# First version of a hand-synchronised adaLN transformer block (causal attention with split-bf16 scores, top-p expert FFN), including its static step planner and the five engine programs

A Trainium2 kernel in raw Bass, reviewed for correctness before it was run.

## The reference

~~~python
import numpy as np
import jax
import jax.numpy as jnp
def _softmax(x, axis=-1):
    return jax.nn.softmax(x, axis=axis)
def _gelu(x):
    return jax.nn.gelu(x, approximate=True)
def _silu(x):
    return jax.nn.silu(x)
def _sigmoid(x):
    return jax.nn.sigmoid(x)
def _layernorm(x, axis=-1, eps=1e-05):
    m = jnp.mean(x, axis=axis, keepdims=True)
    v = jnp.var(x, axis=axis, keepdims=True)
    return (x - m) / jnp.sqrt(v + eps)
def _scatter_add(tgt, idx, src, axis=0):
    return tgt.at[idx].add(src)
def _segment_sum(src, seg, n):
    return jax.ops.segment_sum(src, seg, n)
kernel_name = 'mk_adaln_d1_jaxref_r8_b3495e'
def setup_inputs(seed: int=0):
    np.random.seed(seed)
    _w = jnp.asarray
    def _L0_attn_setup():
        import jax, jax.numpy as jnp
        import numpy as np
        NUM_GROUPS = 8
        key = jax.random.key(seed)
        k1, k2, k3, k4 = jax.random.split(key, 4)
        B, S, D = (1, 512, 128)
        hidden_states = jax.random.normal(k1, (B, S, D), dtype=jnp.float32)
        Wq = jax.random.normal(k2, (D, D), dtype=jnp.float32) * D ** (-0.5)
        Wk = jax.random.normal(k3, (D, D), dtype=jnp.float32) * D ** (-0.5)
        Wv = jax.random.normal(k4, (D, D), dtype=jnp.float32) * D ** (-0.5)
        return {'hidden_states': hidden_states, 'Wq': Wq, 'Wk': Wk, 'Wv': Wv}
    _L0_attn_in = _L0_attn_setup()
    def _L0_ffn_setup():
        import jax, jax.numpy as jnp
        import numpy as np
        TOP_P = 0.3
        key = jax.random.key(seed)
        k1, k2, k3, k4 = jax.random.split(key, 4)
        B, S, D, H, E = (4, 512, 128, 128, 8)
        x = jax.random.normal(k1, (B, S, D), dtype=jnp.float32)
        gate_W = jax.random.normal(k2, (E, D), dtype=jnp.float32) / np.float32(np.sqrt(D))
        expert_W = jax.random.normal(k3, (E, H, D), dtype=jnp.float32) / np.float32(np.sqrt(D))
        out_W = jax.random.normal(k4, (D, H), dtype=jnp.float32) / np.float32(np.sqrt(H))
        return {'x': x, 'gate_W': gate_W, 'expert_W': expert_W, 'out_W': out_W}
    _L0_ffn_in = _L0_ffn_setup()
    _L0_c = _w((lambda *s: np.random.randn(*s).astype(np.float32) * 0.05)(1, 128))
    _L0_wmod = _w((lambda *s: np.random.randn(*s).astype(np.float32) * 0.05)(128, 6 * 128) * 128 ** (-0.5))
    _d = {'L0_attn_hidden_states': _L0_attn_in['hidden_states'], 'L0_attn_Wq': _L0_attn_in['Wq'], 'L0_attn_Wk': _L0_attn_in['Wk'], 'L0_attn_Wv': _L0_attn_in['Wv'], 'L0_ffn_gate_W': _L0_ffn_in['gate_W'], 'L0_ffn_expert_W': _L0_ffn_in['expert_W'], 'L0_ffn_out_W': _L0_ffn_in['out_W'], 'L0_c': _L0_c, 'L0_wmod': _L0_wmod}
    _x0 = _d['L0_attn_hidden_states']
    _d['L0_attn_hidden_states'] = jax.random.normal(jax.random.fold_in(jax.random.key(seed), 1), (1, 2048, 128), dtype=_x0.dtype)
    del _x0
    return _d
def reference(L0_attn_hidden_states, L0_attn_Wq, L0_attn_Wk, L0_attn_Wv, L0_ffn_gate_W, L0_ffn_expert_W, L0_ffn_out_W, L0_c, L0_wmod):
    def _L0_attn_ref(hidden_states, Wq, Wk, Wv):
        import jax, jax.numpy as jnp
        import numpy as np
        NUM_GROUPS = 8
        B, S, D = hidden_states.shape
        H = NUM_GROUPS
        hd = D // H
        scale = hd ** 0.5
        q = (hidden_states @ Wq.T).reshape(B, S, H, hd).transpose(0, 2, 1, 3)
        k = (hidden_states @ Wk.T).reshape(B, S, H, hd).transpose(0, 2, 1, 3)
        v = (hidden_states @ Wv.T).reshape(B, S, H, hd).transpose(0, 2, 1, 3)
        scores = jnp.einsum('bhqd,bhkd->bhqk', q, k) / scale
        causal = jnp.tril(jnp.ones((S, S), dtype=bool))
        scores = jnp.where(causal[None, None], scores, jnp.float32(-jnp.inf))
        probs = jax.nn.softmax(scores, axis=-1)
        context = jnp.einsum('bhqk,bhkd->bhqd', probs, v)
        context = context.transpose(0, 2, 1, 3).reshape(B, S, D)
        return context
    def _L0_ffn_ref(x, gate_W, expert_W, out_W):
        import jax, jax.numpy as jnp
        import numpy as np
        TOP_P = 0.3
        B, S, D = x.shape
        E = gate_W.shape[0]
        N = B * S
        p = jax.nn.softmax(jnp.einsum('bsd,ed->bse', x, gate_W), axis=-1).reshape(N, E)
        tpi = (p > TOP_P).astype(jnp.int32)
        cnt = jnp.sum(tpi[:, :, None] == jnp.arange(E)[None, None, :], axis=1)
        scale = cnt.astype(x.dtype) * p
        x2 = x.reshape(N, D)
        h = jnp.einsum('nd,ehd->neh', x2, expert_W)
        final = jnp.einsum('neh,ne->nh', h, scale)
        out = jnp.einsum('nh,dh->nd', final, out_W).reshape(B, S, D)
        return out
    x = L0_attn_hidden_states
    mod = (_silu(L0_c) @ L0_wmod).reshape(L0_c.shape[0], 6, 1, -1)
    sa, ca, ga, sb, cb, gb = (mod[:, 0], mod[:, 1], mod[:, 2], mod[:, 3], mod[:, 4], mod[:, 5])
    ga = (2 * (ga >= 0) - 1) * jnp.maximum(jnp.abs(ga), 0.25)
    gb = (2 * (gb >= 0) - 1) * jnp.maximum(jnp.abs(gb), 0.25)
    h = _layernorm(x, axis=-1) * (1 + ca) + sa
    x = x + ga * _L0_attn_ref(h, L0_attn_Wq, L0_attn_Wk, L0_attn_Wv)
    h = _layernorm(x, axis=-1) * (1 + cb) + sb
    x = x + gb * _L0_ffn_ref(h, L0_ffn_gate_W, L0_ffn_expert_W, L0_ffn_out_W)
    return x
_drawn_inputs = setup_inputs
def setup_inputs(seed=0):
    import zlib
    import numpy as np
    out = dict(_drawn_inputs(seed))
    spreads = {}
    factors = {}
    for name, (base, spread) in spreads.items():
        noise = np.random.default_rng([zlib.crc32(name.encode()), seed]).standard_normal(out[name].shape)
        drawn = base * np.exp(spread * noise) if base else spread * noise
        out[name] = jnp.asarray(drawn.astype(out[name].dtype))
    for name, factor in factors.items():
        out[name] = (out[name] * factor).astype(out[name].dtype)
    return out
~~~

## The kernel

A first version; none has passed the check yet.

The kernel runs the whole block on one core. A static plan orders the steps, and every engine walks the same list, using a three-bank PSUM ring for ScalarE and a two-slot ring for VectorE. Scores keep near-fp32 accuracy by stacking three bf16 pieces of q and k along the contraction axis, with two extra rows that subtract the row maximum inside the same matmul. Row maxima for later items and preparation of later token groups are spread between the score batches so that TensorE stays busy. The attention gate is folded into Wv and the FFN gate into a fused expert/output weight, and only experts 0 and 1 are computed because the count vector is zero elsewhere.

~~~python
from contextlib import ExitStack
import concourse.bass as bass
from concourse import mybir
F32 = mybir.dt.float32
BF16 = mybir.dt.bfloat16
ALU = mybir.AluOpType
ACT = mybir.ActivationFunctionType
AX = mybir.AxisListType
P = 128
S, D = 2048, 128
NH = 8
HD = D // NH
NE = 8
TOP_P = 0.3
EPS = 1e-5
GATE_FLOOR = 0.25
NT = S // P
TG = 4
GROUP = TG * P
NG = S // GROUP
HALF = 4
NI = 2 * NG
VW = 32
MAIN = 3 * HD
SCORE_SCALE = HD ** -0.5
MASKED = -(2.0 ** 100)
ACT_RING, VEC_RING = 3, 2
PROB_BUFS = 4
PV_LAG = 2
BANK = 512
IN_ACT_RING = {"weights", "ffn_weights", "norm_t", "values", "max_t", "scores", "norm2_t", "logits"}
IN_VEC_RING = {"modulation", "expert_out", "project", "maxima", "context_t", "ffn"}
def item_batches():
    return [(n, j) for n in range(NI) for j in range(TG * (n // 2) + TG)]
def plan():
    steps = [("stats", 0), ("weights",), ("modulation",), ("normalize", 0), ("norm_t", 0), ("project", 0),
             ("ffn_weights",), ("expert_out",), ("values", 0)]
    batches = item_batches()
    first = {}
    for b, (n, j) in enumerate(batches):
        first.setdefault(n, b)
    units = []
    for n in range(NI):
        g = n // 2
        units.append([("maxima", n, i, e, c) for i in range(TG) for e in range(HALF // 2) for c in range(g + 1)])
    def prepare(g):
        return [[("stats", g)], [("normalize", g), ("norm_t", g)], [("project", g), ("values", g)]]
    lead = 3
    due = {n: max(0, first[n] - lead) for n in range(NI)}
    queue = []
    extra = {b: [] for b in range(len(batches) + 16)}
    steps += units[0] + [("max_sum", 0), ("max_t", 0)]
    at = {1: 0, 2: max(0, first[2] - 2), 3: max(0, first[4] - 8)}
    for g in range(1, NG):
        for k, s in enumerate(prepare(g)):
            extra[at[g] + k] += s
    todo = [(n, u) for n in range(1, NI) for u in units[n]]
    done = 0
    needed = {n: sum(len(units[m]) for m in range(1, n + 1)) for n in range(1, NI)}
    owed = 0.0
    pending = []
    for b, (n, j) in enumerate(batches):
        for s in extra[b]:
            steps.append(s)
        rate = max([(needed[m] - done) / max(1, due[m] - b) for m in range(1, NI) if needed[m] > done] or [0])
        owed += rate
        take = []
        while owed >= 1 - 1e-9 and done < len(todo):
            m, u = todo[done]
            take.append(u)
            done += 1
            owed -= 1
            if done == needed[m]:
                take += [("max_sum", m), ("max_t", m)]
        k = (len(take) + 1) // 2
        steps += [("scores", b, 0), ("scores", b, 1)] + take[:k] + [("scores", b, 2), ("scores", b, 3)] + take[k:]
        steps += [s for s in pending if s[0] <= b and steps.extend(s[1])] and []
        pending = [s for s in pending if s[0] > b]
        if b >= PV_LAG:
            steps.append(("probs_v", b - PV_LAG))
            m, jj = batches[b - PV_LAG]
            if jj == TG * (m // 2) + TG - 1:
                pending += finish(m, b)
    for b in range(len(batches) - PV_LAG, len(batches)):
        steps.append(("probs_v", b))
    pending += finish(NI - 1, len(batches))
    for s in sorted(pending, key=lambda s: s[0]):
        steps += s[1]
    return steps
def finish(n, b):
    out = [(b, [("context", n)]), (b + 1, [("context_t", n)])]
    if n % 2:
        g = n // 2
        out += [(b + 1, [("stats2", g)]), (b + 2, [("normalize2", g), ("norm2_t", g)]), (b + 3, [("logits", g)]),
                (b + 4, [("gate", g)]), (b + 5, [("ffn", g)])]
    return out
def block_kernel(nc, x_in, wq_in, wk_in, wv_in, gate_w_in, expert_w_in, out_w_in, c_in, wmod_in, out):
    steps = plan()
    batches = item_batches()
    last_batch = {n: b for b, (n, _) in enumerate(batches)}
    act_slot = {s: k for k, s in enumerate([s for s in steps if s[0] in IN_ACT_RING])}
    vec_slot = {s: k for k, s in enumerate([s for s in steps if s[0] in IN_VEC_RING])}
    diagonal = [b for b, (n, j) in enumerate(batches) if j >= TG * (n // 2)]
    def first_query(b):
        n, j = batches[b]
        return max(0, j - TG * (n // 2)) * P
    def masks_until(b):
        return sum(1 for d in diagonal if d <= b)
    with ExitStack() as ctx:
        def sb(name, shape, dt):
            return ctx.enter_context(nc.sbuf_tensor(name, shape, dt))
        def sem(name):
            return ctx.enter_context(nc.semaphore(name))
        act_ps = ctx.enter_context(nc.psum_tensor("act_ps", [P, ACT_RING, BANK], F32))
        vec_ps = ctx.enter_context(nc.psum_tensor("vec_ps", [P, VEC_RING, 2, BANK], F32))
        ctx_ps = ctx.enter_context(nc.psum_tensor("ctx_ps", [P, BANK], F32))
        x_sb = sb("x_sb", [P, NT, D], F32)
        w_sb = sb("w_sb", [P, 4, D], F32)
        w_t = sb("w_t", [P, 3, D], F32)
        wv_gated = sb("wv_gated", [P, D], F32)
        out_w_t = sb("out_w_t", [P, D], F32)
        gate_w = sb("gate_w", [NE, D], F32)
        gate_w_t = sb("gate_w_t", [P, NE], F32)
        expert_w = sb("expert_w", [P, 2, D], F32)
        ffn_w = sb("ffn_w", [P, 2, D], F32)
        c_col = sb("c_col", [P, 1], F32)
        silu = sb("silu", [P, 4], F32)
        silu_wide = sb("silu_wide", [P, P], F32)
        wmod = sb("wmod", [P, 6, D], F32)
        mod_col = sb("mod_col", [P, 4], F32)
        gates = sb("gates", [P, 2, D], F32)
        gate_raw = sb("gate_raw", [P, 2, D], F32)
        gate_sign = sb("gate_sign", [P, 2, D], F32)
        gate_size = sb("gate_size", [P, 2, D], F32)
        ident = sb("ident", [P, P], F32)
        ident_bf = sb("ident_bf", [P, P], BF16)
        mask = sb("mask", [P, P], BF16)
        ones = sb("ones", [P, P], F32)
        ones_row = sb("ones_row", [2, S], BF16)
        half_neg = sb("half_neg", [P, TG], F32)
        bn = sb("bn", [P, TG, 6], F32)
        mean_var = sb("mean_var", [P, 2, TG, 2], F32)
        var_eps = sb("var_eps", [P, 2, TG], F32)
        rstd = sb("rstd", [P, 2, TG], F32)
        normed = sb("normed", [P, 2, TG, D], F32)
        h_t = sb("h_t", [P, S], F32)
        piece = [sb(f"piece{k}", [P, 2, S], BF16) for k in range(3)]
        left = sb("left", [P, 2, 2, GROUP], F32)
        q_stack = sb("q_stack", [P, NH, S], BF16)
        k_stack = sb("k_stack", [P, NH, S], BF16)
        v_aug = sb("v_aug", [P, NT, NH, VW], F32)
        part_max = sb("part_max", [P, 2, TG, 2, 2, NG], F32)
        neg_max = sb("neg_max", [P, TG * HALF], F32)
        max_piece = sb("max_piece", [P, 2, TG, 2, 2, 2], BF16)
        max_row = sb("max_row", [8, 2, GROUP], BF16)
        probs = sb("probs", [P, PROB_BUFS, HALF, GROUP], F32)
        ctx_t = sb("ctx_t", [P, 2, GROUP], F32)
        ctx_norm = sb("ctx_norm", [P, TG, HALF * HD], F32)
        sum_inv = sb("sum_inv", [P, TG, HALF], F32)
        h2_t = sb("h2_t", [P, GROUP], F32)
        logits = sb("logits", [P, TG, NE], F32)
        top = sb("top", [P, TG], F32)
        shifted = sb("shifted", [P, TG, NE], F32)
        gate_e = sb("gate_e", [P, TG, NE], F32)
        gate_sum = sb("gate_sum", [P, TG], F32)
        gate_inv = sb("gate_inv", [P, TG], F32)
        gate_p = sb("gate_p", [P, TG, NE], F32)
        flags = sb("flags", [P, TG, NE], F32)
        count = sb("count", [P, TG, 2], F32)
        expert_scale = sb("expert_scale", [P, TG, 2], F32)
        ffn_part = sb("ffn_part", [P, TG, D], F32)
        result = sb("result", [P, 2, TG, D], F32)
        scratch = nc.dram_tensor("piece_scratch", (3, 2, D, S), BF16, kind="Internal").ap()
        x_in_sem = [sem(f"x_in{g}") for g in range(NG)]
        w_in = sem("w_in")
        mod_in = sem("mod_in")
        expert_in = sem("expert_in")
        const_ready = sem("const_ready")
        ones_in = sem("ones_in")
        act_filled = sem("act_filled")
        act_drained = sem("act_drained")
        vec_filled = sem("vec_filled")
        vec_drained = sem("vec_drained")
        vec_order = sem("vec_order")
        exp_c = sem("exp_c")
        silu_ready = sem("silu_ready")
        gates_ready = sem("gates_ready")
        wv_ready = sem("wv_ready")
        var_ready = sem("var_ready")
        rstd_ready = sem("rstd_ready")
        pool_order = sem("pool_order")
        norm_ready = sem("norm_ready")
        piece_ready = [sem(f"piece_ready{k}") for k in range(3)]
        stored = [sem(f"stored{g}") for g in range(NG)]
        stored_lo = [sem(f"stored_lo{g}") for g in range(NG)]
        main_in = [sem(f"main_in{g}") for g in range(NG)]
        rest_in = [sem(f"rest_in{g}") for g in range(NG)]
        max_ready = sem("max_ready")
        max_in = [sem(f"max_in{n}") for n in range(NI)]
        masked = sem("masked")
        pv_done = sem("pv_done")
        ctx_copied = sem("ctx_copied")
        shift_ready = sem("shift_ready")
        gate_exp = sem("gate_exp")
        out_stored = sem("out_stored")
        CONSTS = dict(ident=2, ident_bf=4, mask=6, ones=7, half_neg=8, ones_row=9, v_zero=10, v_one=11)
        N_MAIN = 2 * 3 * 2
        N_REST = 2 * (3 + 4)
        norms = [s for s in steps if s[0] in ("stats", "stats2")]
        norm_no = {s: k for k, s in enumerate(norms)}
        main_rows = [(0, 0), (0, 1), (1, 0)]
        rest_rows = {0: [(1, 1), (0, 2), (2, 0)], 1: [(1, 1), (0, 2), (2, 0), (1, 2)]}
        main_at = {0: 0, 1: 64}
        rest_at = {0: MAIN + 2, 1: 0}
        stack_rows = {0: 2 * MAIN + 2, 1: 64 + MAIN + 2}
        x_tiles = x_in.rearrange("b (t p) d -> p (b t) d", p=P)
        out_tiles = out.rearrange("b (t p) d -> p (b t) d", p=P)
        block = ctx.enter_context(nc.Block())
        @block.sync
        def _(sp):
            sp.dma_start(x_sb[:, 0:TG, :], x_tiles[:, 0:TG, :]).then_inc(x_in_sem[0], 16)
            sp.dma_start(c_col[:, :], c_in.rearrange("a d -> d a")).then_inc(mod_in, 16)
            sp.dma_start(wmod[:, :, :], wmod_in.rearrange("d (s n) -> d s n", s=6)).then_inc(mod_in, 16)
            for k, w in enumerate((wq_in, wk_in, wv_in, out_w_in)):
                sp.dma_start(w_sb[:, k, :], w).then_inc(w_in, 16)
            sp.dma_start(gate_w[:, :], gate_w_in).then_inc(w_in, 16)
            sp.dma_start(expert_w[:, :, :], expert_w_in[0:2].rearrange("e h d -> h e d")).then_inc(expert_in, 16)
            for g in range(1, NG):
                sp.dma_start(x_sb[:, TG * g:TG * g + TG, :],
                             x_tiles[:, TG * g:TG * g + TG, :]).then_inc(x_in_sem[g], 16)
            sp.wait_ge(const_ready, CONSTS["ones_row"])
            for h in range(NH):
                r = main_at[h % 2] + MAIN
                sp.dma_start(k_stack[r:r + 2, h, :], ones_row[:, :]).then_inc(ones_in, 16)
            def stack(qk, piece_no, row, odd, cols, done):
                dst = (q_stack, k_stack)[qk][row:row + HD, odd::2, cols]
                src = scratch[piece_no, qk, :, cols].rearrange("(e t p) c -> t p e c", t=2, p=HD)[odd]
                sp.dma_start(dst, src).then_inc(done, 16)
            for step in steps:
                if step[0] == "project":
                    g = step[1]
                    cols = slice(g * GROUP, (g + 1) * GROUP)
                    for k in range(2):
                        sp.wait_ge(piece_ready[k], g + 1)
                        sp.dma_start(scratch[k, :, :, cols].rearrange("a p c -> p a c"),
                                     piece[k][:, :, cols]).then_inc(stored[g], 16)
                    sp.wait_ge(stored[g], 32)
                    for odd in range(2):
                        for r, pieces in enumerate(main_rows):
                            for qk in range(2):
                                stack(qk, pieces[qk], main_at[odd] + r * HD, odd, cols, main_in[g])
                    sp.wait_ge(piece_ready[2], g + 1)
                    sp.dma_start(scratch[2, :, :, cols].rearrange("a p c -> p a c"),
                                 piece[2][:, :, cols]).then_inc(stored_lo[g], 16)
                    sp.wait_ge(stored_lo[g], 16)
                    for odd in range(2):
                        for r, pieces in enumerate(rest_rows[odd]):
                            for qk in range(2):
                                stack(qk, pieces[qk], rest_at[odd] + r * HD, odd, cols, rest_in[g])
                elif step[0] == "max_t":
                    n = step[1]
                    g, first = n // 2, HALF * (n % 2)
                    sp.wait_ge(act_drained, act_slot[step] + 1)
                    for odd in range(2):
                        for a in range(2):
                            r = main_at[odd] + MAIN + a
                            sp.dma_start(q_stack[r:r + 1, first + odd:first + HALF:2, g * GROUP:(g + 1) * GROUP],
                                         max_row[4 * odd + 2 * a:4 * odd + 2 * a + 2, n % 2, :]).then_inc(max_in[n], 16)
                elif step[0] == "ffn":
                    g = step[1]
                    sp.wait_ge(vec_drained, vec_slot[step] + 1)
                    sp.dma_start(out_tiles[:, TG * g:TG * g + TG, :], result[:, g % 2]).then_inc(out_stored, 16)
            sp.wait_ge(out_stored, 16 * NG)
        @block.gpsimd
        def _(pool):
            pool.memset(ident[:, :], 0.0).then_inc(const_ready, 1)
            pool.wait_ge(const_ready, 1)
            pool.affine_select(out=ident[:, :], in_=ident[:, :], compare_op=ALU.not_equal, fill=1.0, base=0,
                               pattern=[[-1, P]], channel_multiplier=1).then_inc(const_ready, 1)
            pool.memset(ident_bf[:, :], 0.0).then_inc(const_ready, 1)
            pool.wait_ge(const_ready, 3)
            pool.affine_select(out=ident_bf[:, :], in_=ident_bf[:, :], compare_op=ALU.not_equal, fill=1.0, base=0,
                               pattern=[[-1, P]], channel_multiplier=1).then_inc(const_ready, 1)
            pool.memset(mask[:, :], 0.0).then_inc(const_ready, 1)
            pool.wait_ge(const_ready, 5)
            pool.affine_select(out=mask[:, :], in_=mask[:, :], compare_op=ALU.is_ge, fill=MASKED, base=0,
                               pattern=[[-1, P]], channel_multiplier=1).then_inc(const_ready, 1)
            pool.memset(ones[:, :], 1.0).then_inc(const_ready, 1)
            pool.memset(half_neg[:, :], -0.5).then_inc(const_ready, 1)
            pool.memset(ones_row[:, :], 1.0).then_inc(const_ready, 1)
            pool.memset(v_aug[:, :, :, :], 0.0).then_inc(const_ready, 1)
            pool.wait_ge(const_ready, CONSTS["v_zero"])
            pool.memset(v_aug[:, :, :, HD:HD + 1], 1.0).then_inc(const_ready, 1)
            for step in steps:
                if step[0] in ("stats", "stats2"):
                    k = norm_no[step]
                    pool.wait_ge(var_ready, k + 1)
                    pool.tensor_tensor(rstd[:, k % 2, :], var_eps[:, k % 2, :], half_neg[:, :],
                                       ALU.pow).then_inc(rstd_ready, 1)
                elif step[0] == "project":
                    g = step[1]
                    cols = slice(g * GROUP, (g + 1) * GROUP)
                    pool.wait_ge(piece_ready[1], g + 1)
                    pool.tensor_tensor(piece[2][:, :, cols], left[:, g % 2], piece[1][:, :, cols],
                                       ALU.subtract).then_inc(piece_ready[2], 1)
                elif step[0] == "scores" and step[2] == HALF - 1 and step[1] in diagonal:
                    b = step[1]
                    q0 = first_query(b)
                    part = probs[:, b % PROB_BUFS, :, q0:q0 + P]
                    pool.wait_ge(act_drained, act_slot[step] + 1)
                    pool.affine_select(out=part, in_=part, compare_op=ALU.is_ge, fill=0.0, base=0,
                                       pattern=[[0, HALF], [1, P]], channel_multiplier=-1).then_inc(masked, 1)
        @block.scalar
        def _(act):
            def drained(instruction):
                instruction.then_inc(act_drained, 1)
            act.wait_ge(mod_in, 32)
            act.activation(silu[:, 0:1], c_col[:, :], ACT.Exp, scale=-1.0).then_inc(exp_c, 1)
            for step in steps:
                if step in act_slot:
                    k = act_slot[step]
                    bank = act_ps[:, k % ACT_RING, :]
                    act.wait_ge(act_filled, k + 1)
                if step[0] == "scores":
                    _, b, e = step
                    q0 = first_query(b)
                    if b >= PROB_BUFS:
                        act.wait_ge(pv_done, b - PROB_BUFS + 1)
                    drained(act.activation(probs[:, b % PROB_BUFS, e, q0:], bank[:, q0:], ACT.Exp, scale=SCORE_SCALE))
                elif step[0] == "weights":
                    drained(act.copy(w_t[:, :, :], bank[:, 0:3 * D].rearrange("p (w n) -> p w n", w=3)))
                elif step[0] == "ffn_weights":
                    act.copy(out_w_t[:, :], bank[:, 0:D])
                    drained(act.copy(gate_w_t[:, :], bank[:, D:D + NE]))
                elif step[0] == "norm_t":
                    g = step[1]
                    act.wait_ge(gates_ready, 1)
                    drained(act.activation(h_t[:, g * GROUP:(g + 1) * GROUP], bank, ACT.Identity,
                                           scale=mod_col[:, 2:3], bias=mod_col[:, 0:1]))
                elif step[0] == "project":
                    g = step[1]
                    act.wait_ge(vec_filled, vec_slot[step] + 1)
                    act.copy(piece[0][:, :, g * GROUP:(g + 1) * GROUP],
                             vec_ps[:, vec_slot[step] % VEC_RING]).then_inc(piece_ready[0], 1)
                elif step[0] == "values":
                    g = step[1]
                    act.wait_ge(const_ready, CONSTS["v_one"])
                    drained(act.copy(v_aug[:, TG * g:TG * g + TG, :, 0:HD],
                                     bank.rearrange("p (t h d) -> p t h d", t=TG, h=NH)))
                elif step[0] == "max_t":
                    n = step[1]
                    if n >= 2:
                        act.wait_ge(max_in[n - 2], 64)
                    rows = bank.bitcast(BF16)[0:8, 0:GROUP]
                    drained(act.copy(max_row[:, n % 2, :], rows))
                elif step[0] == "context":
                    n = step[1]
                    act.wait_ge(pv_done, last_batch[n] + 1)
                    if n >= 2:
                        act.wait_ge(vec_filled, vec_slot[("context_t", n - 2)] + 1)
                    act.copy(ctx_t[:, n % 2, :], ctx_ps[:, :]).then_inc(ctx_copied, 1)
                elif step[0] == "norm2_t":
                    g = step[1]
                    if g:
                        act.wait_ge(vec_filled, vec_slot[("ffn", g - 1)] + 1)
                    drained(act.activation(h2_t[:, :], bank, ACT.Identity,
                                           scale=mod_col[:, 3:4], bias=mod_col[:, 1:2]))
                elif step[0] == "logits":
                    g = step[1]
                    if g:
                        act.wait_ge(shift_ready, g)
                    drained(act.copy(logits[:, :, :], bank[:, 0:TG * NE].rearrange("p (t e) -> p t e", t=TG)))
                elif step[0] == "gate":
                    g = step[1]
                    act.wait_ge(shift_ready, g + 1)
                    act.activation(gate_e[:, :, :], shifted[:, :, :], ACT.Exp).then_inc(gate_exp, 1)
        @block.vector
        def _(dve):
            chain = [0]
            def link(instruction):
                chain[0] += 1
                instruction.then_inc(vec_order, 1)
                dve.wait_ge(vec_order, chain[0])
            dve.wait_ge(exp_c, 1)
            link(dve.tensor_scalar(silu[:, 1:2], silu[:, 0:1], 1.0, None, ALU.add))
            link(dve.reciprocal(silu[:, 2:3], silu[:, 1:2]))
            link(dve.tensor_tensor(silu[:, 3:4], c_col[:, :], silu[:, 2:3], ALU.mult))
            dve.wait_ge(const_ready, CONSTS["ones"])
            dve.tensor_scalar(silu_wide[:, :], ones[:, :], silu[:, 3:4], None, ALU.mult).then_inc(silu_ready, 1)
            for step in steps:
                if step in vec_slot:
                    k = vec_slot[step]
                    banks = vec_ps[:, k % VEC_RING]
                    dve.wait_ge(vec_filled, k + 1)
                if step[0] == "maxima":
                    _, n, i, e, c = step
                    width = min(BANK, (TG * (n // 2) + i + 1) * P - c * BANK)
                    dve.tensor_reduce(part_max[:, n % 2, i, :, e, c], banks[:, :, 0:width], AX.X,
                                      ALU.max).then_inc(vec_drained, 1)
                elif step[0] in ("stats", "stats2"):
                    g, k = step[1], norm_no[step]
                    if step[0] == "stats":
                        dve.wait_ge(x_in_sem[g], 16)
                    for t in range(TG):
                        instruction = dve.bn_stats(bn[:, t, :], x_sb[:, TG * g + t, :])
                    link(instruction)
                    for t in range(TG):
                        instruction = dve.bn_aggr(mean_var[:, k % 2, t, :], bn[:, t, :])
                    link(instruction)
                    if k >= 2:
                        dve.wait_ge(rstd_ready, k - 1)
                    dve.tensor_scalar(var_eps[:, k % 2, :], mean_var[:, k % 2, :, 1], EPS, None,
                                      ALU.add).then_inc(var_ready, 1)
                elif step[0] in ("normalize", "normalize2"):
                    g = step[1]
                    k = norm_no[("stats" + step[0][9:], g)]
                    if k >= 2:
                        name, h = norms[k - 2]
                        dve.wait_ge(act_filled, act_slot[("norm" + name[5:] + "_t", h)] + 1)
                    dve.wait_ge(rstd_ready, k + 1)
                    for t in range(TG):
                        dve.tensor_scalar(normed[:, k % 2, t, :], x_sb[:, TG * g + t, :], mean_var[:, k % 2, t, 0:1],
                                          rstd[:, k % 2, t:t + 1], ALU.subtract, ALU.mult).then_inc(norm_ready, 1)
                elif step[0] == "modulation":
                    dve.tensor_copy(mod_col[:, 0:2], banks[:, 0, 0:2])
                    dve.tensor_scalar(mod_col[:, 2:4], banks[:, 0, 2:4], 1.0, None, ALU.add)
                    raw = banks[:, 1, 0:2 * D].rearrange("p (g d) -> p g d", g=2)
                    dve.tensor_copy(gate_raw[:, :, :], raw).then_inc(vec_drained, 1)
                    dve.wait_ge(vec_drained, k + 1)
                    link(dve.tensor_scalar(gate_sign[:, :, :], gate_raw[:, :, :], 0.0, 2.0, ALU.is_ge, ALU.mult))
                    link(dve.tensor_scalar(gate_sign[:, :, :], gate_sign[:, :, :], -1.0, None, ALU.add))
                    link(dve.scalar_tensor_tensor(gate_size[:, :, :], gate_raw[:, :, :], -1.0, gate_raw[:, :, :],
                                                  ALU.mult, ALU.max))
                    link(dve.scalar_tensor_tensor(gates[:, :, :], gate_size[:, :, :], GATE_FLOOR, gate_sign[:, :, :],
                                                  ALU.max, ALU.mult))
                    dve.wait_ge(act_drained, act_slot[("weights",)] + 1)
                    dve.tensor_tensor(wv_gated[:, :], w_t[:, 2, :], gates[:, 0, :],
                                      ALU.mult).then_inc(gates_ready, 1)
                elif step[0] == "expert_out":
                    dve.tensor_tensor(ffn_w[:, :, :], banks[:, 0, 0:2 * D].rearrange("p (e d) -> p e d", e=2),
                                      gates[:, 1:2, :].broadcast_to([P, 2, D]), ALU.mult).then_inc(vec_drained, 1)
                elif step[0] == "project":
                    g = step[1]
                    cols = slice(g * GROUP, (g + 1) * GROUP)
                    dve.wait_ge(piece_ready[0], g + 1)
                    if g >= 2:
                        dve.wait_ge(piece_ready[2], g - 1)
                    dve.tensor_tensor(left[:, g % 2], banks, piece[0][:, :, cols],
                                      ALU.subtract).then_inc(vec_drained, 1)
                    dve.wait_ge(vec_drained, k + 1)
                    dve.tensor_copy(piece[1][:, :, cols], left[:, g % 2]).then_inc(piece_ready[1], 1)
                elif step[0] == "max_sum":
                    n = step[1]
                    g = n // 2
                    dve.wait_ge(vec_drained, vec_slot[("maxima", n, TG - 1, HALF // 2 - 1, g)] + 1)
                    link(dve.tensor_reduce(neg_max[:, :], part_max[:, n % 2, :, :, :, 0:g + 1].rearrange(
                        "p i t e c -> p (i t e) c"), AX.X, ALU.max, negate=True))
                    whole = neg_max[:, :].rearrange("p (i e) -> p i e", e=2)
                    pieces = max_piece[:, n % 2].rearrange("p i t a e -> p (i t) a e")
                    if n >= 2:
                        dve.wait_ge(act_filled, act_slot[("max_t", n - 2)] + 1)
                    link(dve.tensor_copy(pieces[:, :, 0, :], whole))
                    dve.tensor_tensor(pieces[:, :, 1, :], whole, pieces[:, :, 0, :],
                                      ALU.subtract).then_inc(max_ready, 1)
                    dve.wait_ge(max_ready, n + 1)
                elif step[0] == "context_t":
                    n = step[1]
                    g, first = n // 2, (n % 2) * HALF * HD
                    heads = banks[:, 0, :].rearrange("p (t h v) -> p t h v", t=TG, h=HALF)
                    link(dve.reciprocal(sum_inv[:, :, :], heads[:, :, :, HD]))
                    dve.tensor_tensor(ctx_norm[:, :, :].rearrange("p t (h d) -> p t h d", h=HALF),
                                      heads[:, :, :, 0:HD],
                                      sum_inv[:, :, :].unsqueeze(3).broadcast_to([P, TG, HALF, HD]),
                                      ALU.mult).then_inc(vec_drained, 1)
                    dve.wait_ge(vec_drained, k + 1)
                    part = x_sb[:, TG * g:TG * g + TG, first:first + HALF * HD]
                    link(dve.tensor_tensor(part, part, ctx_norm[:, :, :], ALU.add))
                elif step[0] == "gate":
                    g = step[1]
                    dve.wait_ge(act_drained, act_slot[("logits", g)] + 1)
                    link(dve.tensor_reduce(top[:, :], logits[:, :, :], AX.X, ALU.max))
                    dve.tensor_tensor(shifted[:, :, :], logits[:, :, :],
                                      top[:, :].unsqueeze(2).broadcast_to([P, TG, NE]),
                                      ALU.subtract).then_inc(shift_ready, 1)
                    dve.wait_ge(gate_exp, g + 1)
                    link(dve.tensor_reduce(gate_sum[:, :], gate_e[:, :, :], AX.X, ALU.add))
                    link(dve.reciprocal(gate_inv[:, :], gate_sum[:, :]))
                    link(dve.tensor_tensor(gate_p[:, :, :], gate_e[:, :, :],
                                           gate_inv[:, :].unsqueeze(2).broadcast_to([P, TG, NE]), ALU.mult))
                    link(dve.tensor_scalar(flags[:, :, :], gate_p[:, :, :], TOP_P, None, ALU.is_gt))
                    link(dve.tensor_reduce(count[:, :, 1], flags[:, :, :], AX.X, ALU.add))
                    link(dve.tensor_scalar(count[:, :, 0], count[:, :, 1], -1.0, float(NE), ALU.mult, ALU.add))
                    link(dve.tensor_tensor(expert_scale[:, :, :], count[:, :, :], gate_p[:, :, 0:2], ALU.mult))
                elif step[0] == "ffn":
                    g = step[1]
                    if g >= 2:
                        dve.wait_ge(out_stored, 16 * (g - 1))
                    flat = banks.rearrange("p b (t e d) -> p (b t) e d", t=TG // 2, e=2)
                    for t in range(TG):
                        instruction = dve.scalar_tensor_tensor(
                            ffn_part[:, t, :], flat[:, t, 0, :], expert_scale[:, t, 0:1], x_sb[:, TG * g + t, :],
                            ALU.mult, ALU.add)
                    link(instruction)
                    for t in range(TG):
                        instruction = dve.scalar_tensor_tensor(
                            result[:, g % 2, t, :], flat[:, t, 1, :], expert_scale[:, t, 1:2], ffn_part[:, t, :],
                            ALU.mult, ALU.add)
                        if t == TG - 2:
                            instruction.then_inc(vec_order, 1)
                            chain[0] += 1
                            dve.wait_ge(vec_order, chain[0])
                    instruction.then_inc(vec_drained, 1)
        @block.tensor
        def _(pe):
            for step in steps:
                if step in act_slot:
                    k = act_slot[step]
                    bank = act_ps[:, k % ACT_RING, :]
                    filled = act_filled
                    if k >= ACT_RING:
                        pe.wait_ge(act_drained, k - ACT_RING + 1)
                if step in vec_slot:
                    k = vec_slot[step]
                    banks = vec_ps[:, k % VEC_RING]
                    filled = vec_filled
                    if k >= VEC_RING:
                        pe.wait_ge(vec_drained, k - VEC_RING + 1)
                last = None
                if step[0] == "scores":
                    _, b, e = step
                    n, j = batches[b]
                    g, h, q0 = n // 2, HALF * (n % 2) + e, first_query(b)
                    if j == 0 and e == 0:
                        pe.wait_ge(max_in[n], 64)
                        if n == 0:
                            pe.wait_ge(ones_in, 16 * NH)
                        pe.wait_ge(rest_in[g], 16 * N_REST)
                    rows = stack_rows[h % 2]
                    last = pe.matmul(bank[:, q0:], k_stack[0:rows, h, j * P:(j + 1) * P],
                                     q_stack[0:rows, h, g * GROUP + q0:(g + 1) * GROUP], start=True, stop=True)
                elif step[0] == "maxima":
                    _, n, i, e, c = step
                    g = n // 2
                    tile = TG * g + i
                    pe.wait_ge(main_in[g], 16 * N_MAIN)
                    width = min(BANK, (tile + 1) * P - c * BANK)
                    for odd in range(2):
                        h = HALF * (n % 2) + 2 * e + odd
                        r = main_at[odd]
                        last = pe.matmul(banks[:, odd, 0:width], q_stack[r:r + MAIN, h, tile * P:(tile + 1) * P],
                                         k_stack[r:r + MAIN, h, c * BANK:c * BANK + width],
                                         start=True, stop=c < g)
                    if c == g:
                        pe.wait_ge(const_ready, CONSTS["mask"])
                        for odd in range(2):
                            last = pe.matmul(banks[:, odd, width - P:width], ident_bf[:, :], mask[:, :],
                                             start=False, stop=True)
                elif step[0] == "probs_v":
                    b = step[1]
                    n, j = batches[b]
                    g, q0 = n // 2, first_query(b)
                    pe.wait_ge(act_drained, act_slot[("scores", b, HALF - 1)] + 1)
                    if b in diagonal:
                        pe.wait_ge(masked, masks_until(b))
                    if j % TG == 0 and n % 2 == 0 and j // TG == g:
                        pe.wait_ge(act_drained, act_slot[("values", g)] + 1)
                    if j == 0 and n:
                        pe.wait_ge(ctx_copied, n)
                    for e in range(HALF):
                        last = pe.matmul(ctx_ps[VW * e:VW * e + VW, q0:], v_aug[:, j, HALF * (n % 2) + e, :],
                                         probs[:, b % PROB_BUFS, e, q0:], start=(j == 0),
                                         stop=(j == TG * g + TG - 1))
                    filled = pv_done
                elif step[0] == "weights":
                    pe.wait_ge(const_ready, CONSTS["ident"])
                    pe.wait_ge(w_in, 16 * 5)
                    for w in range(3):
                        last = pe.transpose(bank[:, w * D:(w + 1) * D], w_sb[:, w, :], ident[:, :])
                elif step[0] == "ffn_weights":
                    pe.transpose(bank[:, 0:D], w_sb[:, 3, :], ident[:, :])
                    last = pe.transpose(bank[:, D:D + NE], gate_w[:, :], ident[0:NE, 0:NE])
                elif step[0] == "modulation":
                    pe.wait_ge(silu_ready, 1)
                    for m, s in enumerate((0, 3, 1, 4)):
                        pe.matmul(banks[:, 0, m:m + 1], wmod[:, s, :], silu[:, 3:4], start=True, stop=True)
                    for m, s in enumerate((2, 5)):
                        last = pe.matmul(banks[:, 1, m * D:(m + 1) * D], silu_wide[:, :], wmod[:, s, :],
                                         start=True, stop=True)
                elif step[0] == "expert_out":
                    pe.wait_ge(expert_in, 16)
                    pe.wait_ge(act_drained, act_slot[("ffn_weights",)] + 1)
                    for m in range(2):
                        last = pe.matmul(banks[:, 0, m * D:(m + 1) * D], expert_w[:, m, :], out_w_t[:, :],
                                         start=True, stop=True)
                elif step[0] in ("norm_t", "norm2_t"):
                    m = norm_no[("stats" + step[0][4:-2], step[1])]
                    for t in range(TG):
                        pe.wait_ge(norm_ready, TG * m + t + 1)
                        last = pe.transpose(bank[:, t * P:(t + 1) * P], normed[:, m % 2, t, :], ident[:, :])
                elif step[0] == "project":
                    g = step[1]
                    pe.wait_ge(act_drained, act_slot[("norm_t", g)] + 1)
                    for qk in range(2):
                        last = pe.matmul(banks[:, qk, :], w_t[:, qk, :], h_t[:, g * GROUP:(g + 1) * GROUP],
                                         start=True, stop=True)
                elif step[0] == "values":
                    g = step[1]
                    pe.wait_ge(gates_ready, 1)
                    for t in range(TG):
                        last = pe.matmul(bank[:, t * D:(t + 1) * D], h_t[:, (TG * g + t) * P:(TG * g + t + 1) * P],
                                         wv_gated[:, :], start=True, stop=True)
                elif step[0] == "max_t":
                    n = step[1]
                    pe.wait_ge(max_ready, n + 1)
                    rows = bank.bitcast(BF16)
                    for i in range(TG):
                        last = pe.transpose(rows[0:8, i * P:(i + 1) * P],
                                            max_piece[:, n % 2, i].rearrange("p t a e -> p (t a e)"), ident_bf[:, :])
                elif step[0] == "context_t":
                    n = step[1]
                    pe.wait_ge(ctx_copied, n + 1)
                    for t in range(TG):
                        last = pe.transpose(banks[:, 0, t * P:(t + 1) * P], ctx_t[:, n % 2, t * P:(t + 1) * P],
                                            ident[:, :])
                elif step[0] == "logits":
                    g = step[1]
                    pe.wait_ge(act_drained, act_slot[("norm2_t", g)] + 1)
                    for t in range(TG):
                        last = pe.matmul(bank[:, t * NE:(t + 1) * NE], h2_t[:, t * P:(t + 1) * P], gate_w_t[:, :],
                                         start=True, stop=True)
                elif step[0] == "ffn":
                    g = step[1]
                    for t in range(TG):
                        last = pe.matmul(banks[:, t // 2, (t % 2) * 2 * D:(t % 2 + 1) * 2 * D],
                                         h2_t[:, t * P:(t + 1) * P], ffn_w[:, :, :].rearrange("p e d -> p (e d)"),
                                         start=True, stop=True)
                if last is not None:
                    last.then_inc(filled, 1)
_INS = ["L0_attn_hidden_states", "L0_attn_Wq", "L0_attn_Wk", "L0_attn_Wv", "L0_ffn_gate_W", "L0_ffn_expert_W",
        "L0_ffn_out_W", "L0_c", "L0_wmod"]
def kernel(**inputs):
    import numpy as np
    import concourse.bacc as bacc
    from concourse.bass_utils import run_bass_kernel_spmd
    nc = bacc.Bacc("TRN2", target_bir_lowering=False, num_devices=1)
    arrays, args = {}, []
    for name in _INS:
        a = np.ascontiguousarray(inputs[name])
        arrays[f"in_{name}"] = a
        args.append(nc.dram_tensor(f"in_{name}", a.shape, mybir.dt.from_np(a.dtype), kind="ExternalInput").ap())
    out = nc.dram_tensor("out_x", (1, S, D), F32, kind="ExternalOutput").ap()
    block_kernel(nc, *args, out)
    r = run_bass_kernel_spmd(nc, [arrays], core_ids=[0])
    return r.results[0]["out_x"]
~~~

## The check

The check is the build for the chip, then a run in the instruction-level simulator with its race detector on. The run must end, and the outputs must be finite and agree with the reference within bounds. The ways it can end:

A. it passes
B. a data race: two accesses to the same memory (SBUF, PSUM or DRAM) that nothing orders, a PSUM bank conflict among them
C. a semaphore race: a wait that different increments can meet, or an increment or clear that is not ordered with a wait and can change what the wait sees
D. deadlock or hang: instructions wait on each other for ever, whether the build finds the cycle, the simulator stops, or the run times out
E. NaN or inf turns up in an output or on the way
F. wrong values: finite, but they differ from the reference by more than the check allows
G. a read of memory that was never written or still holds another tile's data, or an access out of bounds
H. the build refuses the kernel: no space, an operand or instruction that the hardware rules do not allow, or a check of the builder such as low-precision accumulation
I. the chip stops the program with an error

## The review, before the run

**Plan order (least trusted).** Every engine executes `steps` in list order, so a step may only wait for work placed earlier in the list.

`item_batches` gives 4, 4, 8, 8, 12, 12, 16, 16 batches, so `first` = 0, 4, 8, 16, 24, 36, 48, 64. With `lead = 3`, `due[1] = 1` and `due[2] = 5`. `units[1]` has 8 entries and `units[2]` has 16, so `needed[1] = 8` and `needed[2] = 24`.

- Batch 0: the rate is max(8/1, 24/5, 40/13, …) = 8. All eight units of item 1 are taken, then `max_sum` and `max_t` for item 1. `extra[0]` holds `("stats", 1)`.
- Batch 1: `extra[1]` holds `normalize` and `norm_t` of group 1. The rate is (24 − 8)/(5 − 1) = 4, so four `("maxima", 2, …)` units are emitted here.
- Batch 2: with `at = {1: 0, …}` and `extra[at[g] + k] += s`, `("project", 1)` is the third entry of `prepare(1)` and lands here, after those four units.

Item 2 belongs to group 1. At its first unit TensorE runs `pe.wait_ge(main_in[g], 16 * N_MAIN)` with g = 1, that is 192. The only increments of `main_in[1]` come from SP's `stack(...)` DMAs in `("project", 1)`. Before issuing them SP waits `piece_ready[0] >= 2`. ScalarE raises that count only after `vec_filled` from TensorE's own project matmul, which sits behind the blocked wait. The cycle is PE → SP → ACT → PE, and nothing else raises `main_in[1]`. All engines then stall.

Groups 2 and 3 are safe. `at[2] = 6` puts project 2 at batch 8, while item 4's units start around batch 11. `at[3] = 16` puts project 3 at batch 18, well before item 6's units. Only group 1 is scheduled too late.

**Rings.** Each ACT-ring step increments `act_filled` and `act_drained` once, and each VEC-ring step increments its pair once, in list order. PE's `k - RING + 1` waits match. Banks total 3 + 4 + 1 = 8. In `project`, ACT and DVE read the same banks in turn through `piece_ready[0]`.

**DMA counts.** `w_in` 5×16, `mod_in` 32, `stored[g]` 32, `main_in` 12×16, `rest_in` 14×16, `max_in[n]` 4×16 and `ones_in` 8×16 are all waited at their full totals.

The exception is `dve.wait_ge(out_stored, 16 * (g - 1))`. At g = 3 stores 1 and 2 may both be in flight on one semaphore. The Trainium skill's page "DMA: Bandwidth & Descriptors" says such a wait can pass before the first transfer has landed. This is a real weakness, but it lies far behind the stall.

**Buffers in reuse.** These are each ordered by a quoted wait:
- `probs` by `pv_done`, plus `masked` for diagonal batches.
- `ctx_ps` by `ctx_copied`.
- `left` by `piece_ready[2]`.
- `normed` by `act_filled`.
- `max_row` by `max_in[n-2]`.
- `h2_t` by `vec_filled` of the previous `ffn`.

**PSUM accumulation.** PV outputs sit in four separate quadrants. `start=(j == 0)` covers all 512 columns, and later diagonal batches add on subranges. The skill page "PSUM — Partial Sum Buffer" scopes the clear to bank × quadrant, so the heads do not disturb each other. The mask matmul adds to already written columns.

**Layouts and initialisation.** Even stacks fill rows 0–97 and odd stacks rows 0–113, so no unwritten row is contracted. `v_aug` is zeroed before use, so all 32 rows per head are finite. SBUF comes to about 201 KiB, under 208.

**Build.** The max-row DMA pairs a `[1, 2, 512]` destination with a `[2, 512]` source, so a strict shape check could refuse it. Pool `ALU.pow` and output partition 96 are further small risks.

**Numerics.** Unmasked future scores reach `Exp` before being zeroed. Scaled scores have a spread near 1, so no overflow is expected. The gate, count and FFN algebra match the reference.

Chances: A 0.02, B 0.04, C 0.04, D 0.76, E 0.01, F 0.02, G 0.02, H 0.08, I 0.01.

Forecast: D

## The result

The version deadlocked.

~~~text
DeadlockException: Deadlock detected!
simulate(): machine quiescent with 28 timeline(s) still parked — deadlock:
  core 0 I-118: parked on SemWait { wait: SyncWait { sync_type: semaphore, id: 122, ant_name: Some("piece_ready0"), wait_mode: sem_ge_imm, wait_value: Some(2), wait_reg: None }, receive_overhead_ns: 0 }
  core 0 I-1542: parked on SemWait { wait: SyncWait { sync_type: semaphore, id: 111, ant_name: Some("vec_filled"), wait_mode: sem_ge_imm, wait_value: Some(20), wait_reg: None }, receive_overhead_ns: 7 }
  core 0 I-1544: parked on DeviceAcquire { device: Engine { engine: DVE, component: WAIT_STAGE }, role: OTHER, parts: DeviceParts { mask: 65535, mode: 0 } }
  core 0 I-1546: parked on DeviceAcquire { device: Engine { engine: DVE, component: WAIT_STAGE }, role: OTHER, parts: DeviceParts { mask: 65535, mode: 0 } }
  core 0 I-1548: parked on DeviceAcquire { device: Engine { engine: DVE, component: WAIT_STAGE }, role: OTHER, parts: DeviceParts { mask: 65535, mode: 0 } }
  core 0 I-1550: parked on DeviceAcquire { device: Engine { engine: DVE, component: WAIT_STAGE }, role: OTHER, parts: DeviceParts { mask: 65535, mode: 0 } }
  core 0 I-2370: parked on DeviceAcquire { device: Engine { engine: PE, component: WAIT_STAGE }, role: OTHER, parts: DeviceParts { mask: 65535, mode: 0 } }
  core 0 I-2370: parked on SemWait { wait: SyncWait { sync_type: semaphore, id: 134, ant_name: Some("main_in1"), wait_mode: sem_ge_imm, wait_value: Some(192), wait_reg: None }, receive_overhead_ns: 29 }
  core 0 I-2371: parked on DeviceAcquire { device: Engine { engine: PE, component: WAIT_STAGE }, role: OTHER, parts: DeviceParts { mask: 65535, mode: 0 } }
  core 0 I-2373: parked on DeviceAcquire { device: Engine { engine: PE, component: WAIT_STAGE }, role: OTHER, parts: DeviceParts { mask: 65535, mode: 0 } }
  core 0 I-290: parked on SemWait { wait: SyncWait { sync_type: semaphore, id: 110, ant_name: Some("act_drained"), wait_mode: sem_ge_imm, wait_value: Some(15), wait_reg: None }, receive_overhead_ns: 35 }
  core 0 I-292: parked on DeviceAcquire { device: Engine { engine: Pool, component: WAIT_STAGE }, role: OTHER, parts: DeviceParts { mask: 65535, mode: 0 } }
  core 0 I-294: parked on DeviceAcquire { device: Engine { engine: Pool, component: WAIT_STAGE }, role: OTHER, parts: DeviceParts { mask: 65535, mode: 0 } }
  core 0 I-296: parked on DeviceAcquire { device: Engine { engine: Pool, component: WAIT_STAGE }, role: OTHER, parts: DeviceParts { mask: 65535, mode: 0 } }
[cut]
~~~

## The repair

A later version passed the same check. Against the failing version:

~~~diff
--- before.py
+++ after.py
@@ -49,9 +49,9 @@
     due = {n: max(0, first[n] - lead) for n in range(NI)}
     queue = []
     extra = {b: [] for b in range(len(batches) + 16)}
-    steps += units[0] + [("max_sum", 0), ("max_t", 0)]
-    at = {1: 0, 2: max(0, first[2] - 2), 3: max(0, first[4] - 8)}
-    for g in range(1, NG):
+    steps += sum(prepare(1), []) + units[0] + [("max_sum", 0), ("max_t", 0)]
+    at = {2: 0, 3: first[2]}
+    for g in range(2, NG):
         for k, s in enumerate(prepare(g)):
             extra[at[g] + k] += s
     todo = [(n, u) for n in range(1, NI) for u in units[n]]
@@ -67,6 +67,8 @@
         take = []
         while owed >= 1 - 1e-9 and done < len(todo):
             m, u = todo[done]
+            if ("project", m // 2) not in steps:
+                break
             take.append(u)
             done += 1
             owed -= 1
@@ -202,7 +204,7 @@
         ctx_copied = sem("ctx_copied")
         shift_ready = sem("shift_ready")
         gate_exp = sem("gate_exp")
-        out_stored = sem("out_stored")
+        out_stored = [sem(f"out_stored{g}") for g in range(NG)]
         CONSTS = dict(ident=2, ident_bf=4, mask=6, ones=7, half_neg=8, ones_row=9, v_zero=10, v_one=11)
         N_MAIN = 2 * 3 * 2
         N_REST = 2 * (3 + 4)
@@ -269,8 +271,9 @@
                 elif step[0] == "ffn":
                     g = step[1]
                     sp.wait_ge(vec_drained, vec_slot[step] + 1)
-                    sp.dma_start(out_tiles[:, TG * g:TG * g + TG, :], result[:, g % 2]).then_inc(out_stored, 16)
-            sp.wait_ge(out_stored, 16 * NG)
+                    sp.dma_start(out_tiles[:, TG * g:TG * g + TG, :], result[:, g % 2]).then_inc(out_stored[g], 16)
+            for g in range(NG):
+                sp.wait_ge(out_stored[g], 16)
         @block.gpsimd
         def _(pool):
             pool.memset(ident[:, :], 0.0).then_inc(const_ready, 1)
@@ -494,7 +497,7 @@
                 elif step[0] == "ffn":
                     g = step[1]
                     if g >= 2:
-                        dve.wait_ge(out_stored, 16 * (g - 1))
+                        dve.wait_ge(out_stored[g - 2], 16)
                     flat = banks.rearrange("p b (t e d) -> p (b t) e d", t=TG // 2, e=2)
                     for t in range(TG):
                         instruction = dve.scalar_tensor_tensor(
~~~

## Which parts matter

Each of these was run through the same check:

- only the part of the repair at lines 52 to 54 (from `steps += units[0] + [("max_sum", 0), ("max_t", 0)]`) of the failing version: failed with a semaphore race ("SemaphoreRace: DVE (I-2077) waits for semaphore $155 out_stored >= 16, which can be met by SP (I-230) (incremented it to 16) and also by SP (I-237) (incremented it to 32): on hardware the wait may pass after either.")
- only the part of the repair at lines 70 to 70 (from `take.append(u)`) of the failing version: failed with a semaphore race ("SemaphoreRace: DVE (I-2172) waits for semaphore $155 out_stored >= 32, which can be met by SP (I-237) (incremented it to 32) and also by SP (I-249) (incremented it to 48): on hardware the wait may pass after either.")
- the repair without its part at lines 52 to 54 (from `steps += units[0] + [("max_sum", 0), ("max_t", 0)]`) of the failing version: passed the check
- the repair without its part at lines 70 to 70 (from `take.append(u)`) of the failing version: passed the check

## Why

**The fault.** `plan()` puts units of item 2 into the step list before the step that makes their input. Three lines cause it:
- `at = {1: 0, 2: max(0, first[2] - 2), 3: max(0, first[4] - 8)}`
- `extra[at[g] + k] += s`, which places group 1's `project` (k = 2) at batch 2
- the `while owed >= 1 - 1e-9 and done < len(todo):` loop, which never checks that a unit's group has been projected

**Pacing.** `needed[1]` = 8 and `due[1]` = 1, so batch 0 takes all eight units of item 1. At batch 1 the rate is (24 − 8)/(5 − 1) = 4, so four units of item 2 (group 1) are emitted there.

**Code order around the stop.**
- TensorE: `norm_t` 1, scores (1,0) and (1,1), `("maxima", 2, 0, 0, 0)`, `("maxima", 2, 0, 0, 1)`, scores (1,2) and (1,3), two more maxima, and only in batch 2 `("project", 1)`.
- ScalarE: scores (1,2) and (1,3) come before `("project", 1)`.
- SP: after `("max_t", 1)` its next work is `("project", 1)`.

**Who waits for whom.**
- TensorE stops in the first item 2 unit at `pe.wait_ge(main_in[g], 16 * N_MAIN)`, with g = 1. This is the message's `main_in1`, value 192 = 16 × 12.
- Only SP's `stack` DMAs of `("project", 1)` raise `main_in[1]`. SP is parked before them on `piece_ready0`, value 2.
- ScalarE's copy in `("project", 1)` must supply that increment. The copy needs the project matmul, which TensorE holds behind its own wait. In program order ScalarE also needs scores (1,2) first, and TensorE has not reached those.

**Other entries in the message agree.**
- The vector ring fills slots 0 to 2 with `modulation`, `project` 0 and `expert_out`, 3 to 10 with item 0 and 11 to 18 with item 1. Slot 19 is the first item 2 unit, so VectorE waits for `vec_filled` 20.
- On the ACT ring scores (1,3) is slot 14, so Pool waits for `act_drained` 15 before masking batch 1.

**What the repair does.**
- Lines 52 to 54 emit all of `prepare(1)` before item 0's units. `main_in[1]` then has its producer ahead of every consumer.
- The guard `if ("project", m // 2) not in steps:` followed by `break` postpones a unit until its group's `project` is in the list. `owed` is kept, so the units come later. With the old `at`, batch 2 appends `project` 1 before it takes units.

Both are real cures of the order. The runs show that either is enough. Each alone ended the deadlock, and the repair passed without the one and without the other.

**A second fault.** Each schedule part alone then failed with a semaphore race on `out_stored`. All four output stores increment one semaphore, and `dve.wait_ge(out_stored, 16 * (g - 1))` may be met by more than one of them: >= 16 by the increment to 16 or to 32, >= 32 by the increment to 32 or to 48. The per-group list `out_stored[g]`, its increments and its waits give each wait a single producer. These lines have nothing to do with the deadlock, but the single-part runs show that neither schedule part alone passes.

**Not settled.**
- The message is cut, so ScalarE's exact parking place is not visible.
- Splitting `out_stored` with no schedule change was not run. By the code it would still deadlock.
- Within lines 52 to 54, moving `prepare(1)` and the new `at` were not run apart.
- That groups 2 and 3 were placed early enough in the old plan rests on arithmetic alone.

## On a chip

The chip would hang as well. TensorE's wait needs DMAs that SP issues only after a matmul standing later in TensorE's own stream; the Trainium skill's "TensorE: Matmul & The Clock Gate" says matmuls stay in program order, and "Debugging Trainium Hangs" names an unsatisfiable set of semaphore waits as a cause of hangs. No chip run is shown.

## The review in hindsight

The review was right in letter and in cause. The deciding step was to work out the planner's numbers: "The rate is (24 − 8)/(5 − 1) = 4, so four `("maxima", 2, …)` units are emitted here", set against `("project", 1)` landing at batch 2. That turned a pacing heuristic into a definite order, and the message confirmed it with `main_in1` at 192 and `piece_ready0` at 2.

Its account of ScalarE could have been finer. It described the edge from `piece_ready[0]` to the project matmul. By program order ScalarE has to stop earlier, at scores (1,2), which TensorE never issues. The cycle is the same.

It also flagged `dve.wait_ge(out_stored, 16 * (g - 1))` as a shared-semaphore weakness behind the stall. Both schedule-only runs then failed on exactly that semaphore, so placing it second was right.

Its statement that groups 2 and 3 are scheduled early enough agrees with the rate arithmetic (item 4's first unit at batch 11, `project` 2 at batch 8). No run tests it by itself.

## What to carry to other kernels

When one generated list drives several in-order engines, write out the first batches with real numbers and check that the step producing each semaphore stands before every step that waits for it. In a planner that paces work by deadlines, check that no unit is emitted before its input's producer, and that a postponed unit still stands before the steps that wait for it. Here an explicit readiness test, or emitting `prepare(1)` earlier, each ended the deadlock. A deadlock can hide a later fault, so after clearing it look again at every semaphore shared by several DMAs. One semaphore per outstanding store let this kernel's waits pass the check.
